# A change to a kernel

A Trainium2 kernel in Tile. Each change is traced through the code before it is run; then its result is given, and at the end why.

## The inputs

From the reference program:

~~~python
kernel_name = 'mk_gnn_ffn_d1_gnn_r16_0338d9'
~~~

The reference program's inputs, by name, type and shape:

~~~text
x: float32 [625, 768]
src: int32 [20000]
dst: int32 [20000]
L0_gnn_W1: float32 [768, 1024]
L0_gnn_a_src1: float32 [4, 256]
L0_gnn_a_dst1: float32 [4, 256]
L0_gnn_b1: float32 [1024]
L0_gnn_g1: float32 [1024]
L0_gnn_be1: float32 [1024]
L0_gnn_Wr1: float32 [768, 1024]
L0_gnn_br1: float32 [1024]
L0_gnn_W2: float32 [1024, 768]
L0_gnn_a_src2: float32 [1, 768]
L0_gnn_a_dst2: float32 [1, 768]
L0_gnn_b2: float32 [768]
L0_gnn_g2: float32 [768]
L0_gnn_be2: float32 [768]
L0_gnn_Wr2: float32 [1024, 768]
L0_gnn_br2: float32 [768]
L0_ffn_ln1_g: float32 [768]
L0_ffn_ln1_b: float32 [768]
L0_ffn_ln2_g: float32 [768]
L0_ffn_ln2_b: float32 [768]
L0_ffn_Wq: float32 [12, 768, 64]
L0_ffn_Wk: float32 [12, 768, 64]
L0_ffn_Wv: float32 [12, 768, 64]
L0_ffn_Wp: float32 [768, 768]
L0_ffn_bp: float32 [768]
L0_ffn_Wg: float32 [768, 8]
L0_ffn_W1: float32 [8, 768, 3072]
L0_ffn_b1: float32 [8, 3072]
L0_ffn_W2: float32 [8, 3072, 768]
L0_ffn_b2: float32 [8, 768]
~~~

## The kernel

This version passes the check below. Parts that the changes do not touch are left out, as marked.

~~~python
from contextlib import ExitStack
import concourse.bass as bass
import concourse.tile as tile
from concourse import mybir
from concourse.bass import ds
from concourse.masks import make_identity
from concourse._compat import with_exitstack
F32 = mybir.dt.float32
F16 = mybir.dt.float16
BF16 = mybir.dt.bfloat16
I32 = mybir.dt.int32
U32 = mybir.dt.uint32
AF = mybir.ActivationFunctionType
OP = mybir.AluOpType
AX = mybir.AxisListType
PSUM = bass.MemoryType.PSUM
DRAM = bass.MemoryType.DRAM
N = 625
R = 125
T = N // R
D = 768
KD = D // 128
HC = 1024
KH = HC // 128
HEADS, HID = 4, 256
NE = 20000
EJ = NE // R
GJ = 8
G = EJ // GJ
SH = (N + 1) // 2
FIELD = 4096.0
PART = 16
ROUND = 12582912.0
H, HS = 12, 64
# ... lines 35 to 41 stand in the diff
NEG = -1.0e30
EPS = 1e-5
ORDER = mybir.DependencyInfo(mybir.DependencyClass.Sync, mybir.DependencyReason.DATA)
def row_bcast(v, n):
    return bass.AP(tensor=v.tensor, offset=v.offset, ap=[[0, R], [1, n]])
@with_exitstack
def gnn_moe_kernel(ctx: ExitStack, tc: tile.TileContext, p, out):
    nc = tc.nc
    const = ctx.enter_context(tc.tile_pool(name="const", bufs=1))
    keep = ctx.enter_context(tc.tile_pool(name="keep", bufs=1))
    small = ctx.enter_context(tc.tile_pool(name="small", bufs=4))
    dram = ctx.enter_context(tc.tile_pool(name="dram", bufs=1, space=DRAM))
    early = ctx.enter_context(ExitStack())
    wp = early.enter_context(tc.tile_pool(name="wp", bufs=4))
    xg = dram.tile([NR, D], F32, name="xg")
    xr = dram.tile([NR, D + 1], F32, name="xr")
    xid = keep.tile([R, T, D + 1], F32, name="xid")
    x = xid[:, :, :D]
    nc.gpsimd.iota(xid.bitcast(I32)[:, :, D:D + 1].rearrange("p t o -> p (t o)"),
                   pattern=[[R, T]], base=0, channel_multiplier=1)
# ... lines 62 to 69 left out
    ident = const.tile([128, 128], F32, name="ident")
# ... lines 71 to 75 left out
    nc.gpsimd.affine_select(before32, before32, pattern=[[1, R]], compare_op=OP.is_gt, fill=0.0,
                            base=0, channel_multiplier=-1)
    before = const.tile([R, R], BF16, name="before")
    nc.vector.tensor_copy(before, before32)
    ones = const.tile([R, R], BF16, name="ones")
    nc.vector.memset(ones, 1.0)
    idr = ident[:R, :R]
# ... lines 83 to 99 left out
    with tc.tile_pool(name="gnn", bufs=1) as gp:
        C = gp.tile([R, T, N], F32, name="C")
        yT = gp.tile([128, KD, N], F32, name="yT")
        xl = gp.tile([R, T, HC], F32, tag="xl", name="xl1")
        rows = gp.tile([R, HEADS, N], F32, tag="rows", name="rows1")
# ... lines 105 to 109 left out
        with tc.tile_pool(name="oneh", bufs=12) as op_, \
                tc.tile_pool(name="cps", bufs=1, space=PSUM) as cps_, \
                tc.tile_pool(name="pps", bufs=3, space=PSUM) as pps:
# ... lines 113 to 123 left out
            iota = etile([N], "iota", F16)
# ... lines 125 to 128 left out
            dst = etile([G, GJ], "dst")
            nc.vector.tensor_copy(dst, edges[:, 1])
            src = etile([G, GJ], "src")
# ... lines 132 to 136 left out
            past = etile([G, GJ], "past")
# ... lines 138 to 141 left out
            pt0 = pps.tile([128, 512], F32, tag="p1", name="pt0")
# ... lines 143 to 202 left out
                        tp = pps.tile([128, 4, 128], F32, tag="p1", name="tpy")
# ... lines 204 to 209 left out
                        pp = pps.tile([128, 512], F32, tag="p1", name="pp1")
# ... lines 211 to 223 left out
                    tp = pps.tile([128, 4, 128], F32, tag="p1", name="tpa1")
# ... lines 225 to 268 left out
            ptot = pps.tile([128, 512], F32, tag="p1", name="ptot")
# ... lines 270 to 288 left out
        with tc.tile_pool(name="gw", bufs=3) as gw, \
                tc.tile_pool(name="gps", bufs=3, space=PSUM) as ps:
            def turn(dst, src, k, t):
                tp = ps.tile([128, 8, 128], F32, tag="p2", name="tp")
                for i in range(k):
                    nc.tensor.transpose(tp[:, i, :R], src[:, i * 128:(i + 1) * 128], idr)
                nc.scalar.copy(dst[:, :, cols(t)], tp[:, :k, :R])
# ... lines 296 to 311 left out
                            junk = gw.tile([R, HC], F32, tag="hw", name="junk")
# ... lines 313 to 315 left out
                rows = gp.tile([R, HEADS, N], F32, tag="rows", name="rows2")
# ... lines 317 to 352 left out
            w2 = halves("w2", p["L0_gnn_W2"], KH, 384)
# ... lines 354 to 359 left out
            for t in range(T):
                agg, inv = gather_messages(t, HEADS, pieces, xl, rows, al)
                pr = ps.tile([128, 1024], F32, tag="p2", name="pr")
                for i in range(2):
                    for c in range(KD):
                        nc.tensor.matmul(pr[:R, i * 512:(i + 1) * 512], yT[:, c, cols(t)],
                                         wr1[i][:, c, :], start=(c == 0), stop=(c == KD - 1))
                hw = gw.tile([R, HC], F32, tag="hw", name="hw1")
                for h in range(HEADS):
                    c = slice(h * HID, (h + 1) * HID)
                    nc.vector.scalar_tensor_tensor(hw[:, c], agg[:R, c], inv[:, h:h + 1], b1[:, c],
                                                   op0=OP.mult, op1=OP.add)
                norm_affine(hw, hw, HC, g1, be1)
# ... lines 373 to 385 stand in the diff
            rows, al = alphas(xl, 1, D, p["L0_gnn_a_src2"], p["L0_gnn_a_dst2"])
            b2 = load_bc("bc2", p["L0_gnn_b2"], D)
            g2 = load_bc("bc3", p["L0_gnn_g2"], D)
            be2 = load_bc("bc0", p["L0_gnn_be2"], D)
            br2 = load_bc("bc1", p["L0_gnn_br2"], D)
            pieces = [[(0, 0, 384), (512, 384, 384)]]
            for t in range(T):
                agg, inv = gather_messages(t, 1, pieces, xl, rows, al)
                pr = ps.tile([128, 2, 512], F32, tag="p2", name="pr2")
# ... lines 395 to 398 left out
                hw = gw.tile([R, HC], F32, tag="hw", name="hw2")
                for i in range(2):
                    c = slice(i * 384, (i + 1) * 384)
                    nc.vector.scalar_tensor_tensor(hw[:, c], agg[:R, i * 512:i * 512 + 384],
                                                   inv[:, 0:1], b2[:, c], op0=OP.mult, op1=OP.add)
                norm_affine(hw[:, :D], hw[:, :D], D, g2, be2)
                nc.vector.tensor_add(x[:, t, :], x[:, t, :], hw[:, :D])
                nc.vector.tensor_add(x[:, t, :], x[:, t, :], br2)
                xv = x[:, t, :].rearrange("p (i c) -> p i c", i=2)
                nc.vector.tensor_add(xv, xv, pr[:R, :, :384])
    pos = [keep.tile([R, 1], I32, name=f"pos{t}") for t in range(T)]
    nblk = keep.tile([1, 1], I32, name="nblk")
# ... lines 411 to 432 stand in the diff
            nc.gpsimd.dma_start(bb, p["L0_ffn_b1"][i * E // 2:(i + 1) * E // 2, :]
                                .rearrange("e (k p) -> (e k) p", p=128))
            tb = ps.tile([128, 512], F32, tag="tp", name="tb")
            nc.tensor.transpose(tb[:, :half], bb, ident[:half, :half])
            nc.vector.tensor_copy(bT_all[:, i * E // 2:(i + 1) * E // 2, :],
                                  tb[:, :half].rearrange("p (e k) -> p e k", k=NK))
        def head_weights(name, w, which=(0, 1)):
            got = []
            for i in which:
                t_ = wp.tile([128, 3072], F32, tag="w", name=f"{name}{i}")
                v_ = t_[:, :KD * 384].rearrange("p (k n) -> p k n", k=KD)
# ... lines 444 to 449 left out
        def turn(dst, src, k, t):
            for a in range(0, k, 3):
                tp = ps.tile([128, 512], F32, tag="tp", name="tp")
                for i in range(3):
                    nc.tensor.transpose(tp[:, i * R:(i + 1) * R],
                                        src[:, (a + i) * 128:(a + i + 1) * 128], idr)
                nc.scalar.copy(dst[:, a:a + 3, cols(t)],
                               tp[:, :3 * R].rearrange("p (k t) -> p k t", k=3))
        xx = ap.tile([R, T, D], F32, name="xx")
        hT = ap.tile([128, KD, N], F32, tag="xT", name="hT")
        for t in range(T):
            mu, rs = norm_stats(x[:, t, :], D)
            nc.vector.tensor_scalar(xx[:, t, :], x[:, t, :], mu, rs, op0=OP.subtract, op1=OP.mult)
            hw = aw.tile([R, 2, N], F32, tag="e", name="h", bufs=2)
            hw = hw.rearrange("p h n -> p (h n)")[:, :D]
# ... lines 465 to 468 left out
        nc.gpsimd.affine_select(later, later, pattern=[[-1, N]], compare_op=OP.is_ge, fill=NEG,
                                base=(T - 1) * R, channel_multiplier=1)
        v = a1.tile([R, T, D], F32, name="v")
        w = head_weights("L0_ffn_Wv", p["L0_ffn_Wv"])
        for t in range(T):
            for i in range(2):
                pp = ps.tile([128, 512], F32, tag="p1", name="pv")
                for c in range(KD):
                    nc.tensor.matmul(pp[:R, :384], hT[:, c, cols(t)], w[i][:, c, :],
                                     start=(c == 0), stop=(c == KD - 1))
                (nc.scalar.copy if i else nc.vector.tensor_copy)(v[:, t, i * 384:(i + 1) * 384],
                                                                 pp[:R, :384])
        wq, wk = [], []
# ... lines 482 to 492 stand in the diff
        qk = {}
        def queries_keys(j):
            i, c0 = j // 3, (j % 3) * 128
            qk[j] = [aw.tile([128, N], F32, name=n, bufs=2) for n in ("qT", "kT")]
            for dst, w, scale in ((qk[j][0], wq[i], D ** -0.5), (qk[j][1], wk[i], 1.0)):
                for a, b in ((0, SH), (SH, N)):
                    pp = ps.tile([128, 512], F32, tag="p1", name="pq")
                    for c in range(KD):
                        nc.tensor.matmul(pp[:, :b - a], w[:, c, c0:c0 + 128], hT[:, c, a:b],
# ... lines 502 to 505 left out
        def weigh(j, t):
            n = (t + 1) * R
            if n <= 512:
                both = ps.tile([128, 2, 512], F32, tag="sc", name="sc")
                sc = [both[:R, h, :n] for h in range(2)]
            else:
                sc = [ps.tile([128, 1024], F32, tag="sc", name="sc")[:R, :n] for h in range(2)]
# ... lines 513 to 528 left out
            rd = aw.tile([R, 2, HS], F32, name="rd")
# ... lines 530 to 533 left out
            eT = aw.tile([128, 2, T, R], F32, tag="eT", name="eT", bufs=2)[:R]
            blocks = [(h, u) for h in range(2) for u in range(t + 1)]
            for k in range(0, len(blocks), 4):
                tp = ps.tile([128, 512], F32, tag="tp", name="tpe")
# ... lines 538 to 549 left out
        def mix(j, t):
            eT, rd = state.pop((j, t))
            o = ps.tile([128, 512], F32, tag="p1", name="o")
            for u in range(t + 1):
                for h in range(2):
                    c = (2 * j + h) * HS
                    nc.tensor.matmul(o[h * HS:(h + 1) * HS, :R], v[:, u, c:c + HS], eT[:, h, u, :],
                                     start=(u == 0), stop=(u == t))
            rb = ps.tile([128, 512], F32, tag="tp", name="rdT")
            nc.tensor.transpose(rb[:, :R], rd.rearrange("p h s -> p (h s)"), idr)
# ... lines 560 to 568 stand in the diff
                    nc.tensor.transpose(tp[:, i * R:(i + 1) * R],
                                        src[:, (k + i) * 128:(k + i + 1) * 128], idr)
                nc.scalar.copy(dst[:, k:k + 3, :], tp[:, :3 * R].rearrange("p (k t) -> p k t", k=3))
            return dst
        def finish(t):
            pp = ps.tile([128, 2, 512], F32, tag="sc", name="po")
            for i in range(2):
                for c in range(KD):
                    nc.tensor.matmul(pp[:R, i, :384], aT[:, c, cols(t)], wpj[i][:, c, :],
# ... lines 578 to 618 stand in the diff
            nc.vector.tensor_scalar(ohr[:, t, :], io8, rot[:, 0:1], rot[:, 1:2], op0=OP.subtract,
                                    op1=OP.is_equal)
        for _ in queries_keys(0):
            pass
        units = [(j, t) for j in range(H // 2) for t in range(T)]
        ahead = iter(())
        for i in range(len(units) + 2):
            if i < len(units):
                j, t = units[i]
                if t == 0:
                    for _ in ahead:
                        pass
                    ahead = queries_keys(j + 1) if j + 1 < H // 2 else iter(())
                weigh(j, t)
                next(ahead, None)
            if 1 <= i <= len(units):
# ... lines 635 to 902 stand in the diff
    'L0_gnn_b2', 'L0_gnn_g2', 'L0_gnn_be2', 'L0_gnn_Wr2', 'L0_gnn_br2', 'L0_ffn_ln1_g',
    'L0_ffn_ln1_b', 'L0_ffn_ln2_g', 'L0_ffn_ln2_b', 'L0_ffn_Wq', 'L0_ffn_Wk', 'L0_ffn_Wv',
    'L0_ffn_Wp', 'L0_ffn_bp', 'L0_ffn_Wg', 'L0_ffn_W1', 'L0_ffn_b1', 'L0_ffn_W2', 'L0_ffn_b2',
]
def kernel(**inputs):
    import numpy as _np
    import concourse.bacc as _bacc
# ... lines 910 to 914 left out
    for name in _INS:
        a = _np.ascontiguousarray(inputs[name])
        arrays[f"in_{name}_dram"] = a
        args[name] = nc.dram_tensor(f"in_{name}_dram", a.shape, _mybir.dt.from_np(a.dtype),
                                    kind="ExternalInput").ap()
# ... lines 920 to 924 left out
~~~

## The check

Each version is built for the chip and then run in the instruction-level simulator with its race detector on. The run must end, and the outputs must be finite and agree with the reference within bounds. A version can fail by a data race, a semaphore race, a deadlock, NaN or inf, wrong values, a read of memory that it has not written, or a refusal by the build. The simulator fills memory that was never written with NaN and refuses most reads of bytes that still belong to an earlier tile. Tile gives a tile its slot at its first write; tiles of one tag take their slots in the order in which the code first writes them, while other ready work may be reordered; a deadlock over slots is found when the kernel is built.

## Change 1, to the kernel above

~~~diff
--- before.py
+++ after.py
@@ -35,7 +35,8 @@
 E, DF = 8, 3072
 B = 128
 NS = E * 2 + N // B
-NR = 1024
+RE = 640
+NR = E * RE + B
 FC = 1024
 NFC = DF // FC
 NK = DF // 128
@@ -373,13 +374,6 @@
                 nc.vector.scalar_tensor_tensor(hw, hw, 0.0, pr[:R, :], op0=OP.max, op1=OP.add)
                 nc.vector.tensor_add(hw, hw, br1)
                 turn(h1T, hw, KH, t)
-            zt = gw.tile([128, HC], F32, tag="hw", name="zt")
-            nc.vector.memset(zt[:, :D], 0.0)
-            nc.gpsimd.iota(zt.bitcast(I32)[:, D:D + 1], pattern=[[0, 1]], base=N,
-                           channel_multiplier=0)
-            for buf, w in ((xg, D), (xr, D + 1)):
-                nc.gpsimd.dma_start(buf.rearrange("(b p) d -> p b d", p=B),
-                                    zt[:, None, :w].to_broadcast([128, buf.shape[0] // B, w]))
             wr2 = halves("wr2", p["L0_gnn_Wr2"], KH, 384)
             xl = gp.tile([R, T, HC], F32, tag="xl", name="xl2")
             project(h1T, KH, w2, 384, xl)
@@ -411,22 +405,23 @@
     table = keep.tile([1, 4, NS + 1], I32, name="table")
     first = keep.tile([1, 1], I32, name="first")
     bT_all = keep.tile([128, E, NK], F32, name="bT_all")
-    with tc.tile_pool(name="att", bufs=1) as a1, \
-            tc.tile_pool(name="aw", bufs=3) as aw, \
-            tc.tile_pool(name="rt", bufs=1) as ap, \
-            tc.tile_pool(name="aps", bufs=2, space=PSUM) as ps:
+    sx = ctx.enter_context(tc.tile_pool(name="sx", bufs=1, side="right"))
+    rt = ctx.enter_context(ExitStack())
+    ap = rt.enter_context(tc.tile_pool(name="rt", bufs=1, side="right"))
+    with tc.tile_pool(name="att", bufs=1) as a1, tc.tile_pool(name="aw", bufs=3) as aw,             tc.tile_pool(name="aps", bufs=2, space=PSUM) as ps:
         def load_v(b, v):
             nc.gpsimd.dma_start(b, row_bcast(v, D))
             return b
         l1 = a1.tile([R, 2, D], F32, tag="aT", name="l1")
         l1g = load_v(l1[:, 0, :], p["L0_ffn_ln1_g"])
         l1b = load_v(l1[:, 1, :], p["L0_ffn_ln1_b"])
-        bp, l2g, l2b = (load_v(ap.tile([R, D], F32, name=n), p["L0_ffn_" + m])
+        bp, l2g, l2b = (load_v(ap.tile([B, D], F32, tag=n, name=n)[:R], p["L0_ffn_" + m])
                         for n, m in (("bp", "bp"), ("l2g", "ln2_g"), ("l2b", "ln2_b")))
         wg = ap.tile([128, KD, E], F32, name="wg")
         nc.gpsimd.dma_start(wg, p["L0_ffn_Wg"].rearrange("(k p) e -> p k e", p=128))
-        b2e = ap.tile([E, D], F32, name="b2e")
-        nc.gpsimd.dma_start(b2e, p["L0_ffn_b2"])
+        zt = ap.tile([B, D + 1], F32, tag="zt", name="zt")
+        nc.vector.memset(zt[:, :D], 0.0)
+        nc.gpsimd.iota(zt.bitcast(I32)[:, D:D + 1], pattern=[[0, 1]], base=N, channel_multiplier=0)
         half = E * NK // 2
         for i in range(2):
             bb = aw.tile([half, 128], F32, name="bb", bufs=2)
@@ -482,11 +477,19 @@
         for i in range(2):
             wq.append(head_weights("L0_ffn_Wq", p["L0_ffn_Wq"], (i,))[0])
             wk.append(head_weights("L0_ffn_Wk", p["L0_ffn_Wk"], (i,))[0])
+        sp_order = ExitStack()
+        sp_order.enter_context(tc.manual_schedule(engines={mybir.EngineType.SP}))
         wpj = []
         for i in range(2):
             wpj.append(a1.tile([128, KD, 384], F32, name=f"wpj{i}"))
             nc.sync.dma_start(wpj[i], p["L0_ffn_Wp"][:, i * 384:(i + 1) * 384]
                               .rearrange("(k p) n -> p k n", p=128))
+        nb = NR // B
+        for buf, w in ((xg, D), (xr, D + 1)):
+            v_ = buf.rearrange("(p b) d -> p b d", b=nb)
+            for b in range(0, nb, 8):
+                n = min(8, nb - b)
+                nc.sync.dma_start(v_[:, b:b + n, :], zt[:, None, :w].to_broadcast([B, n, w]))
         h2 = ap.tile([R, T, D], F32, tag="xT", name="h2")
         lg = ap.tile([R, T, E], F32, name="lg")
         aT = a1.tile([128, KD, N], F32, tag="aT", name="aT")
@@ -560,9 +563,7 @@
             rdT = aw.tile([128, R], F32, name="rdT", bufs=2)
             nc.scalar.copy(rdT, rb[:, :R])
             nc.vector.tensor_mul(aT[:, j, cols(t)], o[:, :R], rdT)
-        def tile_turned(src, name):
-            dst = aw.tile([128, 2, T, R], F32, tag="eT", name=name, bufs=2)
-            dst = dst.rearrange("p h u t -> p (h u) t")[:, :KD, :]
+        def tile_turned(src, dst):
             for k in range(0, KD, 3):
                 tp = ps.tile([128, 512], F32, tag="tp", name="tp")
                 for i in range(3):
@@ -578,41 +579,61 @@
                                      start=(c == 0), stop=(c == KD - 1))
             xv = xx[:, t, :].rearrange("p (i c) -> p i c", i=2)
             nc.vector.tensor_add(xv, xv, pp[:R, :, :384])
-            nc.vector.tensor_add(xx[:, t, :], xx[:, t, :], bp)
             norm_affine(h2[:, t, :], xx[:, t, :], D, l2g, l2b)
         def gate(t):
-            h2T = tile_turned(h2[:, t, :], "h2T")
+            h2T = ap.tile([128, KD, R], F32, name="h2T")
+            tile_turned(h2[:, t, :], h2T)
             pl = ps.tile([128, 512], F32, tag="p1", name="pl")
             for c in range(KD):
                 nc.tensor.matmul(pl[:R, :E], h2T[:, c, :], wg[:, c, :],
                                  start=(c == 0), stop=(c == KD - 1))
             nc.vector.tensor_copy(lg[:, t, :], pl[:R, :E])
         ef = ap.tile([R, T], F32, name="ef")
-        oh = ap.tile([R, T, E], F32, name="oh")
+        oh = ap.tile([R, T, E], BF16, name="oh")
         ohr = ap.tile([R, T, E], BF16, name="ohr")
         io8 = ap.tile([R, E], F32, name="io8")
         nc.gpsimd.iota(io8, pattern=[[1, E]], base=0, channel_multiplier=0,
                        allow_small_or_imprecise_dtypes=True)
-        down8 = ap.tile([R, E], F32, name="down8")
-        nc.gpsimd.iota(down8, pattern=[[-1, E]], base=E, channel_multiplier=0,
-                       allow_small_or_imprecise_dtypes=True)
         origin = ap.tile([R, 1], F32, name="origin")
+        def best(a):
+            mx = small.tile([R, 8], F32, name="mx")
+            nc.vector.max(mx, a)
+            mi = small.tile([R, 8], U32, name="mi")
+            nc.vector.max_index(mi, mx, a)
+            return mi[:, 0:1]
         def choose(t):
-            mx = small.tile([R, 8], F32, name="mx")
-            nc.vector.max(mx, lg[:, t, :])
-            mi = small.tile([R, 8], U32, name="mi")
-            nc.vector.max_index(mi, mx, lg[:, t, :])
-            nc.vector.tensor_copy(ef[:, t:t + 1], mi[:, 0:1])
+            nc.vector.tensor_copy(ef[:, t:t + 1], best(lg[:, t, :]))
+            nc.vector.tensor_scalar(oh[:, t, :], io8, ef[:, t:t + 1], None, op0=OP.is_equal)
             if t == 0:
-                ohb = ap.tile([R, E], BF16, name="ohb")
-                nc.vector.tensor_scalar(ohb, io8, ef[:, 0:1], None, op0=OP.is_equal)
                 pc = ps.tile([128, 512], F32, tag="p1", name="pc")
-                nc.tensor.matmul(pc[:R, :E], ones, ohb, start=True, stop=True)
-                key = ap.tile([R, E], F32, name="key")
-                nc.vector.scalar_tensor_tensor(key, pc[:R, :E], 0.0, down8, op0=OP.is_gt, op1=OP.mult)
-                nc.vector.tensor_reduce(origin, key, AX.X, OP.max)
-                nc.vector.tensor_scalar(origin, origin, -1.0, float(E), op0=OP.mult, op1=OP.add)
+                nc.tensor.matmul(pc[:R, :E], ones, oh[:, 0, :], start=True, stop=True)
+                c0 = small.tile([R, E], F32, name="c0")
+                nc.vector.tensor_copy(c0, pc[:R, :E])
+                nc.vector.tensor_copy(origin, best(c0))
                 nc.vector.tensor_copy(first, origin[0:1, :])
+        scatters = {}
+        def scatter(buf, src, t):
+            s = nc.gpsimd.indirect_dma_start(
+                out=buf, out_offset=bass.IndirectOffsetOnAxis(ap=pos[t], axis=0),
+                in_=src, in_offset=None)
+            for q in scatters.setdefault(id(buf), []):
+                tc.declare_no_dep(s.ins, q.ins, reason="other rows")
+            scatters[id(buf)].append(s)
+        def send(t):
+            pk = ps.tile([128, 512], F32, tag="p1", name="pk")
+            for s in range(t + 1):
+                nc.tensor.matmul(pk[:R, :E], before if s == t else ones, oh[:, s, :],
+                                 start=(s == 0), stop=(s == t))
+            rank = small.tile([R, E], F32, name="rank")
+            slot = small.tile([R, 1], F32, name="slot")
+            nc.vector.tensor_tensor_reduce(rank, pk[:R, :E], oh[:, t, :], scale=1.0, scalar=0.0,
+                                           op0=OP.mult, op1=OP.add, accum_out=slot)
+            nc.vector.scalar_tensor_tensor(pos[t], ef[:, t:t + 1], float(RE), slot, op0=OP.mult,
+                                           op1=OP.add)
+            scatter(xg, h2[:, t, :], t)
+            nc.vector.tensor_add(x[:, t, :], x[:, t, :], xx[:, t, :])
+            scatter(xr, xid[:, t, :], t)
+        def rotate(t):
             rot = small.tile([R, 2], F32, name="rot")
             nc.vector.tensor_sub(rot[:, 0:1], ef[:, t:t + 1], origin)
             nc.vector.tensor_scalar(rot[:, 1:2], rot[:, 0:1], 0.0, float(E), op0=OP.is_lt, op1=OP.mult)
@@ -635,268 +656,243 @@
                 turn_probs(*units[i - 1])
             if i >= 2:
                 j, t = units[i - 2]
+                if j == H // 2 - 1 and t:
+                    gate(t - 1)
+                    choose(t - 1)
+                    send(t - 1)
+                    rotate(t - 1)
                 mix(j, t)
+                if j == 0:
+                    nc.vector.tensor_add(xx[:, t, :], xx[:, t, :], bp)
                 if j == H // 2 - 1:
                     finish(t)
-                    if t:
-                        gate(t - 1)
-                        choose(t - 1)
-        gate(T - 1)
-        choose(T - 1)
-        pk = ps.tile([128, 1024], F32, tag="sc", name="pk")
-        for s in range(T):
-            nc.tensor.matmul(pk[:R, 512:512 + E], ones, ohr[:, s, :], start=(s == 0), stop=(s == T - 1))
-        for t in range(T):
-            for s in range(t + 1):
-                nc.tensor.matmul(pk[:R, t * E:(t + 1) * E], before if s == t else ones, ohr[:, s, :],
-                                 start=(s == 0), stop=(s == t))
-        def row8(name, n=1):
-            return ap.tile([R, n, E] if n > 1 else [R, E], F32, name=name)
-        cnt = pk[:R, 512:512 + E]
-        full, left = row8("full"), row8("left")
-        nc.vector.tensor_scalar(full, cnt, 0.5 - B / 2, 1.0 / B, op0=OP.add, op1=OP.mult)
-        nc.vector.tensor_scalar(full, full, ROUND, -ROUND, op0=OP.add, op1=OP.add)
-        nc.vector.scalar_tensor_tensor(left, full, -float(B), cnt, op0=OP.mult, op1=OP.add)
-        over = row8("over", 4)
-        for i in range(4):
-            nc.vector.tensor_scalar(over[:, i, :], left, 32.0 * i, None, op0=OP.is_gt)
-        kinds = row8("kinds", 3)
-        nc.vector.tensor_add(kinds[:, 0, :], full, over[:, 3, :])
-        nc.vector.tensor_sub(kinds[:, 1, :], over[:, 1, :], over[:, 3, :])
-        nc.vector.tensor_sub(kinds[:, 2, :], over[:, 0, :], over[:, 1, :])
-        nc.vector.tensor_add(kinds[:, 2, :], kinds[:, 2, :], over[:, 2, :])
-        nc.vector.tensor_sub(kinds[:, 2, :], kinds[:, 2, :], over[:, 3, :])
-        size = row8("size", 2)
-        nc.vector.scalar_tensor_tensor(size[:, 0, :], kinds[:, 0, :], 2.0, kinds[:, 1, :],
-                                       op0=OP.mult, op1=OP.add)
-        nc.vector.scalar_tensor_tensor(size[:, 0, :], size[:, 0, :], 2.0, kinds[:, 2, :],
-                                       op0=OP.mult, op1=OP.add)
-        nc.vector.tensor_add(size[:, 1, :], kinds[:, 0, :], kinds[:, 1, :])
-        nc.vector.tensor_add(size[:, 1, :], size[:, 1, :], kinds[:, 2, :])
-        inc = [size]
-        for i in range(3):
-            s = 1 << i
-            a = row8(f"inc{i}", 2)
-            nc.vector.tensor_copy(a[:, :, :s], inc[-1][:, :, :s])
-            nc.vector.tensor_add(a[:, :, s:], inc[-1][:, :, s:], inc[-1][:, :, :E - s])
-            inc.append(a)
-        inc = inc[-1]
-        base = row8("base", 2)
-        nc.vector.tensor_sub(base, inc, size)
-        prod = ap.tile([R, T, E], F32, name="prod")
-        nc.vector.scalar_tensor_tensor(
-            prod, base[:, None, 0, :].to_broadcast([R, T, E]), 32.0,
-            pk[:R, :T * E].rearrange("p (t e) -> p t e", t=T), op0=OP.mult, op1=OP.add)
-        nc.vector.tensor_mul(prod, prod, ohr)
-        slot = ap.tile([R, T], F32, name="slot")
-        nc.vector.tensor_reduce(slot, prod, AX.X, OP.add)
-        scatters = []
-        for t in range(T):
-            nc.vector.tensor_copy(pos[t], slot[:, t:t + 1])
-            s = nc.gpsimd.indirect_dma_start(
-                out=xg, out_offset=bass.IndirectOffsetOnAxis(ap=pos[t], axis=0),
-                in_=h2[:, t, :], in_offset=None)
-            for q in scatters:
-                tc.declare_no_dep(s.ins, q.ins, reason="other rows")
-            scatters.append(s)
-        nc.vector.tensor_copy(nblk, inc[0:1, 1, E - 1:E])
-        ios = ap.tile([1, NS, E], F32, name="ios")
-        nc.gpsimd.iota(ios, pattern=[[1, NS], [0, E]], base=0, channel_multiplier=0,
-                       allow_small_or_imprecise_dtypes=True)
-        ioe = ap.tile([1, NS, E], F32, name="ioe")
-        nc.gpsimd.iota(ioe, pattern=[[0, NS], [1, E]], base=0, channel_multiplier=0,
-                       allow_small_or_imprecise_dtypes=True)
-        sel = ap.tile([1, NS, E], F32, name="sel")
-        nc.vector.tensor_tensor(sel, inc[0:1, None, 1, :].to_broadcast([1, NS, E]), ios, op=OP.is_le)
-        tabf = ap.tile([1, 4, NS + 1], F32, name="tabf")
-        nc.vector.memset(tabf, 0.0)
-        who = ap.tile([1, NS], F32, name="who")
-        nc.vector.tensor_reduce(who, sel, AX.X, OP.add)
-        nc.vector.tensor_scalar_min(who, who, float(E - 1))
-        nc.vector.tensor_tensor(sel, ioe, who[:, :, None].to_broadcast([1, NS, E]), op=OP.is_equal)
-        mine = ap.tile([1, 4, NS], F32, name="mine")
-        for i, a in enumerate((base[0:1, 0, :], base[0:1, 1, :], kinds[0:1, 0, :], kinds[0:1, 1, :])):
-            m = ap.tile([1, NS, E], F32, name=f"mine{i}")
-            nc.vector.tensor_mul(m, sel, a[:, None, :].to_broadcast([1, NS, E]))
-            nc.vector.tensor_reduce(mine[:, i, :], m, AX.X, OP.add)
-        unit, begin, wides, has64 = (mine[:, i, :] for i in range(4))
-        loc = ap.tile([1, 4, NS], F32, name="loc")
-        nc.vector.tensor_sub(loc[:, 0, :], ios[:, :, 0], begin)
-        nc.vector.tensor_scalar(tabf[:, 1, 1:NS], loc[:, 0, 1:], 0.0, None, op0=OP.is_equal)
-        nc.vector.tensor_sub(loc[:, 1, :], loc[:, 0, :], wides)
-        nc.vector.scalar_tensor_tensor(loc[:, 2, :], loc[:, 1, :], 0.0, has64, op0=OP.is_equal,
-                                       op1=OP.mult)
-        nc.vector.tensor_scalar(loc[:, 3, :], loc[:, 1, :], 0.0, 2.0, op0=OP.is_ge, op1=OP.mult)
-        nc.vector.tensor_sub(tabf[:, 2, :NS], loc[:, 3, :], loc[:, 2, :])
-        nc.vector.tensor_scalar(loc[:, 1, :], loc[:, 1, :], 0.0, -2.0, op0=OP.max, op1=OP.mult)
-        nc.vector.scalar_tensor_tensor(unit, loc[:, 0, :], 4.0, unit, op0=OP.mult, op1=OP.add)
-        nc.vector.tensor_add(unit, unit, loc[:, 1, :])
-        nc.vector.tensor_scalar(tabf[:, 3, :NS], unit, float((NR - B) // 32), None, op0=OP.min)
-        nc.vector.tensor_scalar(who, who, origin[0:1, :], None, op0=OP.add)
-        nc.vector.tensor_scalar(loc[:, 2, :], who, float(E), -float(E), op0=OP.is_ge, op1=OP.mult)
-        nc.vector.tensor_add(tabf[:, 0, :NS], who, loc[:, 2, :])
-        nc.vector.tensor_copy(table, tabf)
-        for t in range(T):
-            nc.vector.tensor_scalar(oh[:, t, :], io8, ef[:, t:t + 1], None, op0=OP.is_equal)
-            pt = ps.tile([128, 512], F32, tag="p1", name="pt")
-            nc.tensor.matmul(pt[:E, :R], oh[:, t, :], idr, start=True, stop=True)
-            ohT = aw.tile([E, R], F32, name="ohT")
-            nc.vector.tensor_copy(ohT, pt[:E, :R])
-            pb = ps.tile([128, 2, 512], F32, tag="sc", name="pb")
-            for i in range(2):
-                nc.tensor.matmul(pb[:R, i, :384], ohT, b2e[:, i * 384:(i + 1) * 384],
-                                 start=True, stop=True)
-            nc.vector.tensor_add(x[:, t, :], x[:, t, :], xx[:, t, :])
-            xv = x[:, t, :].rearrange("p (i c) -> p i c", i=2)
-            nc.vector.tensor_add(xv, xv, pb[:R, :, :384])
-        scatters = []
-        for t in range(T):
-            s = nc.gpsimd.indirect_dma_start(
-                out=xr, out_offset=bass.IndirectOffsetOnAxis(ap=pos[t], axis=0),
-                in_=xid[:, t, :], in_offset=None)
-            for q in scatters:
-                tc.declare_no_dep(s.ins, q.ins, reason="other rows")
-            scatters.append(s)
     early.close()
-    W1, W2 = p["L0_ffn_W1"], p["L0_ffn_W2"]
-    with tc.tile_pool(name="ew", bufs=1, reuse_waits="tile") as ew, \
-            tc.tile_pool(name="mw", bufs=2, reuse_waits="tile") as mw, \
-            tc.tile_pool(name="mps", bufs=2, space=PSUM, reuse_waits="tile") as ps:
-        order = [(0, 0), (0, 1), (1, 0), (0, 2), (1, 1), (1, 2)]
-        w1, w2 = [None] * NFC, [None] * NFC
-        for l, c in order:
-            (w2 if l else w1)[c] = ew.tile([128, FC // 128, D] if l else [128, KD, FC], F32,
-                                           name=f"ew{l}_{c}")
-        def load_weights(e, **cond):
-            for l, c in order:
-                if l:
-                    for k in range(0, FC // 128, 4):
-                        nc.sync.dma_start(
-                            w2[c][:, k:k + 4, :],
-                            W2[ds(e, 1), c * FC + k * 128:c * FC + (k + 4) * 128, :]
-                            .rearrange("o (k p) d -> p (o k) d", p=128), **cond)
-                else:
-                    for k in range(0, KD, 3):
-                        nc.sync.dma_start(
-                            w1[c][:, k:k + 3, :],
-                            W1[ds(e, 1), k * 128:(k + 3) * 128, c * FC:(c + 1) * FC]
-                            .rearrange("o (k p) f -> p (o k) f", p=128), **cond)
-        load_weights(nc.values_load(first[0:1, 0:1], engines=[mybir.EngineType.SP], min_val=0,
-                                    max_val=E - 1))
-        xb = ew.tile([B, D], F32, name="xb")
-        xbT = ew.tile([128, KD, B], F32, name="xbT")
-        def turn_block():
-            for k0, k1 in ((0, 4), (4, KD)):
-                tp = ps.tile([128, 4, 128], F32, tag="tp", name="tpx")
-                for k in range(k0, k1):
-                    nc.tensor.transpose(tp[:, k - k0, :], xb[:, k * 128:(k + 1) * 128], ident)
-                got = nc.vector.tensor_copy(xbT[:, k0:k1, :], tp[:, :k1 - k0, :])
-            return got
-        first_rows = nc.scalar.dma_start(xb, xg[:B, :])
-        first_turned = turn_block()
-        n_blk = nc.values_load(nblk[0:1, 0:1], min_val=1, max_val=NS)
-        with tc.For_i(0, n_blk, 1, iteration_sync="reg_based") as i:
-            e = nc.values_load(table[0:1, 0, ds(i, 1)], min_val=0, max_val=E - 1)
-            new = nc.values_load(table[0:1, 1, ds(i, 1)], min_val=0, max_val=1)
-            kind = nc.values_load(table[0:1, 2, ds(i, 1)], min_val=0, max_val=2)
-            pool = [mybir.EngineType.Pool]
-            row = nc.values_load(table[0:1, 3, ds(i, 1)], engines=pool, min_val=0,
-                                 max_val=(NR - B) // 32)
-            row_next = nc.values_load(table[0:1, 3, ds(i + 1, 1)], engines=pool, min_val=0,
-                                      max_val=(NR - B) // 32)
-            load_weights(e, cond=new)
-            nc.gpsimd.dma_start(xb, xg[ds(row_next * 32, B), :])
-            rb = mw.tile([B, D + 1], F32, name="rb")
-            nc.gpsimd.dma_start(rb, xr[ds(row * 32, B), :])
-            bT = mw.tile([128, NK], F32, name="bT")
-            s = nc.vector.tensor_copy(bT, bT_all[:, ds(e, 1), :].rearrange("p o k -> p (o k)"))
-            tc.add_manual_dep(s.ins, first_rows.ins.name, ORDER)
-            idx = mw.tile([B, 1], I32, name="idx")
-            nc.vector.tensor_copy(idx, rb.bitcast(I32)[:, D:D + 1])
-            py = ps.tile([128, 2, 512], F32, name="py", bufs=1)
-            yo = mw.tile([B, D], F32, name="yo")
-            yv = yo.rearrange("p (i c) -> p i c", i=2)
-            rv = rb[:, :D].rearrange("p (i c) -> p i c", i=2)
-            def turned(ph, n=512):
-                hb = mw.tile([128, 512], F32, name="hb")
-                nc.vector.tensor_copy(hb[:, :n], ph[:, :n])
-                return hb
-            def relu(hbT, hb, cols, n=4):
-                tp = ps.tile([128, 4, 128], F32, tag="tp", name="tph")
-                for k in range(n):
-                    nc.tensor.transpose(tp[:, k, :], hb[:, k * 128:(k + 1) * 128], ident)
-                for k, a, b, f in cols:
-                    nc.scalar.activation(hbT[:, k, a:b], tp[:, k, a:b], AF.Relu, bias=bT[:, f:f + 1])
-            def pipelined(n, first, second):
-                hb = first(0)
-                for c in range(n):
-                    nxt = first(c + 1) if c + 1 < n else None
-                    if c == n - 2:
-                        turn_block()
-                    second(c, hb)
-                    hb = nxt
-            def put(n):
-                s = nc.gpsimd.indirect_dma_start(
-                    out=out, out_offset=bass.IndirectOffsetOnAxis(ap=idx[:n], axis=0),
-                    in_=yo[:n], in_offset=None, bounds_check=N - 1, oob_is_err=False)
-                tc.add_manual_dep(s.ins, first_turned.ins.name, ORDER)
-            with tc.If(kind == 0) as cmp:
-                def first_(c):
-                    ph = ps.tile([128, 512], F32, tag="ph", name="phw")
-                    w, o = w1[c // 2], (c % 2) * 512
-                    for k in range(KD):
-                        nc.tensor.matmul(ph, xbT[:, k, :], w[:, k, o:o + 512],
-                                         start=(k == 0), stop=(k == KD - 1))
-                    return turned(ph)
-                def second(c, hb):
-                    hbT = mw.tile([128, 4, 128], F32, name="hbT")
-                    relu(hbT, hb, [(k, 0, B, 4 * c + k) for k in range(4)])
-                    for k in range(4):
-                        for i in range(2):
-                            nc.tensor.matmul(py[:, i, :384], hbT[:, k, :],
-                                             w2[c // 2][:, 4 * (c % 2) + k, i * 384:(i + 1) * 384],
-                                             start=(c == 0 and k == 0),
-                                             stop=(c == 2 * NFC - 1 and k == 3))
-                pipelined(2 * NFC, first_, second)
-                nc.vector.tensor_add(yv, rv, py[:, :, :384])
-                put(B)
-            def narrow(M):
-                P = B // M
-                C = FC // P
-                def first_(c):
-                    ph = ps.tile([128, 512], F32, tag="ph", name="phn")
-                    for k in range(KD):
-                        for g in range(P):
-                            nc.tensor.matmul(ph[g * M:(g + 1) * M, :C], xbT[:, k, :M],
-                                             w1[c][:, k, g * C:(g + 1) * C],
-                                             start=(k == 0), stop=(k == KD - 1))
-                    return turned(ph, C)
-                def second(c, hb):
-                    hbT = mw.tile([128, 4, 128], F32, name="hbT")
-                    n = C // 128
-                    relu(hbT, hb, [(k, g * M, (g + 1) * M, 8 * c + n * g + k)
-                                   for k in range(n) for g in range(P)], n)
-                    for k in range(n):
-                        for i in range(2):
-                            for g in range(P):
-                                nc.tensor.matmul(py[g * M:(g + 1) * M, i, :384],
-                                                 hbT[:, k, g * M:(g + 1) * M],
-                                                 w2[c][:, n * g + k, i * 384:(i + 1) * 384],
-                                                 start=(c == 0 and k == 0),
-                                                 stop=(c == NFC - 1 and k == n - 1))
-                pipelined(NFC, first_, second)
-                part = mw.tile([M, P - 1, 2, 384], F32, tag="part", name="part", bufs=1)
-                for g in range(1, P):
-                    nc.scalar.copy(part[:, g - 1], py[g * M:(g + 1) * M, :, :384])
-                nc.vector.tensor_add(yv[:M], rv[:M], py[:M, :, :384])
-                for g in range(1, P):
-                    nc.vector.tensor_add(yv[:M], yv[:M], part[:, g - 1])
-                put(M)
-            with cmp.Else():
-                with tc.If(kind == 1) as cmp2:
-                    narrow(64)
-                with cmp2.Else():
-                    narrow(32)
+    W1, W2, b2 = p["L0_ffn_W1"], p["L0_ffn_W2"], p["L0_ffn_b2"]
+    pool, SP, DVE = mybir.EngineType.Pool, mybir.EngineType.SP, mybir.EngineType.DVE
+    first_e = nc.values_load(first[0:1, 0:1], engines=[SP, pool, DVE], min_val=0, max_val=E - 1)
+    w1, w2 = [None] * NFC, [None] * NFC
+    def piece(ew, l, c):
+        (w2 if l else w1)[c] = ew.tile([128, FC // 128, D] if l else [128, KD, FC], F32,
+                                       name=f"ew{l}_{c}")
+    def load_piece(e, l, c, **cond):
+        if l:
+            for k in range(0, FC // 128, 4):
+                nc.sync.dma_start(
+                    w2[c][:, k:k + 4, :],
+                    W2[ds(e, 1), c * FC + k * 128:c * FC + (k + 4) * 128, :]
+                    .rearrange("o (k p) d -> p (o k) d", p=128), **cond)
+        else:
+            for k in range(0, KD, 3):
+                nc.sync.dma_start(
+                    w1[c][:, k:k + 3, :],
+                    W1[ds(e, 1), k * 128:(k + 3) * 128, c * FC:(c + 1) * FC]
+                    .rearrange("o (k p) f -> p (o k) f", p=128), **cond)
+    def load_bias(e, **cond):
+        nc.sync.dma_start(b2b, b2[ds(e, 1), :].to_broadcast([B, D]), **cond)
+    ewa = ctx.enter_context(tc.tile_pool(name="ewa", bufs=1, reuse_waits="tile"))
+    mw = ctx.enter_context(tc.tile_pool(name="mw", bufs=2, reuse_waits="tile"))
+    ps = ctx.enter_context(tc.tile_pool(name="rps", bufs=1, space=PSUM, reuse_waits="tile"))
+    sp = ctx.enter_context(tc.tile_pool(name="sps", bufs=2, space=PSUM, reuse_waits="tile"))
+    piece(ewa, 0, 0)
+    piece(ewa, 1, 0)
+    load_piece(first_e, 0, 0)
+    load_piece(first_e, 1, 0)
+    b2b = mw.tile([B, D], F32, name="b2b", bufs=1)
+    load_bias(first_e)
+    def turn_block(dst, src):
+        for k0, k1 in ((0, 4), (4, KD)):
+            tp = sp.tile([128, 4, 128], F32, tag="tp", name="tpx")
+            for k in range(k0, k1):
+                nc.tensor.transpose(tp[:, k - k0, :], src[:, k * 128:(k + 1) * 128], ident)
+            got = nc.vector.tensor_copy(dst[:, k0:k1, :], tp[:, :k1 - k0, :])
+        return got
+    def sums_so_far(row):
+        rb = mw.tile([B, D + 1], F32, name="rb")
+        nc.gpsimd.dma_start(rb, xr[ds(row, B), :])
+        return rb
+    def biases(e):
+        bT = mw.tile([128, NK], F32, name="bT")
+        return bT, nc.vector.tensor_copy(bT, bT_all[:, ds(e, 1), :].rearrange("p o k -> p (o k)"))
+    def run_step(M, xT, turn_next, bT, rb, after=None):
+        P = B // M
+        C = 512 if P == 1 else FC // P
+        n = DF // (C * P)
+        K = C // 128
+        py = sp.tile([128, 2, 512], F32, name="py", bufs=1)
+        hb, hbT = {}, {}
+        def into(c):
+            ph = sp.tile([128, 512], F32, name="ph")
+            w, o = (w1[c // 2], (c % 2) * C) if P == 1 else (w1[c], 0)
+            for k in range(KD):
+                for g in range(P):
+                    nc.tensor.matmul(ph[g * M:(g + 1) * M, :C], xT[:, k, :M],
+                                     w[:, k, o + g * C:o + (g + 1) * C],
+                                     start=(k == 0), stop=(k == KD - 1))
+            hb[c] = mw.tile([128, 512], F32, name="hb")
+            nc.vector.tensor_copy(hb[c][:, :C], ph[:, :C])
+        def turn(c):
+            tp = sp.tile([128, 4, 128], F32, tag="tp", name="tph")
+            for k in range(K):
+                nc.tensor.transpose(tp[:, k, :], hb[c][:, k * 128:(k + 1) * 128], ident)
+            hbT[c] = mw.tile([128, 4, 128], F32, name="hbT")
+            for k in range(K):
+                for g in range(P):
+                    f, r = c * P * K + g * K + k, slice(g * M, (g + 1) * M)
+                    nc.scalar.activation(hbT[c][:, k, r], tp[:, k, r], AF.Relu, bias=bT[:, f:f + 1])
+        def out_of(c):
+            w, o = (w2[c // 2], (c % 2) * K) if P == 1 else (w2[c], 0)
+            for k in range(K):
+                for i in range(2):
+                    for g in range(P):
+                        nc.tensor.matmul(py[g * M:(g + 1) * M, i, :384],
+                                         hbT[c][:, k, g * M:(g + 1) * M],
+                                         w[:, o + g * K + k, i * 384:(i + 1) * 384],
+                                         start=(c == 0 and k == 0), stop=(c == n - 1 and k == K - 1))
+        got = None
+        with tc.manual_schedule(engines={mybir.EngineType.PE}):
+            into(0)
+            into(1)
+            turn(0)
+            for c in range(n):
+                if c + 2 < n:
+                    into(c + 2)
+                elif c + 2 == n:
+                    got = turn_next()
+                if c + 1 < n:
+                    turn(c + 1)
+                out_of(c)
+        idx = mw.tile([B, 1], I32, name="idx")
+        nc.vector.tensor_copy(idx[:M], rb.bitcast(I32)[:M, D:D + 1])
+        yo = mw.tile([B, D], F32, name="yo")
+        nc.vector.tensor_add(yo[:M], rb[:M, :D], b2b[:M])
+        yv = yo.rearrange("p (i c) -> p i c", i=2)[:M]
+        for g in range(P):
+            nc.vector.tensor_add(yv, yv, py[g * M:(g + 1) * M, :, :384])
+        s = nc.gpsimd.indirect_dma_start(
+            out=out, out_offset=bass.IndirectOffsetOnAxis(ap=idx[:M], axis=0),
+            in_=yo[:M], in_offset=None, bounds_check=N - 1, oob_is_err=False)
+        if after is not None:
+            tc.add_manual_dep(s.ins, after.ins.name, ORDER)
+        return got
+    xa = sx.tile([B, D], F32, name="xa")
+    nc.gpsimd.dma_start(xa, xg[ds(first_e * RE, B), :])
+    ra = sums_so_far(first_e * RE)
+    xaT = sx.tile([128, KD, B], F32, name="xaT")
+    turn_block(xaT, xa)
+    gate(T - 1)
+    choose(T - 1)
+    send(T - 1)
+    rotate(T - 1)
+    pc = ps.tile([128, 512], F32, tag="p1", name="cnt")
+    for i, n in ((0, T), (1, T - 1)):
+        for s in range(n):
+            nc.tensor.matmul(pc[:1, i * E:(i + 1) * E], ones[:, :1], ohr[:, s, :], start=(s == 0),
+                             stop=(s == n - 1))
+    def row8(name, *shape):
+        return ap.tile([1, *shape], F32, name=name)
+    done = row8("done", 1)
+    nc.vector.tensor_scalar(done, pc[:1, E:E + 1], float(B), None, op0=OP.min)
+    cnt = row8("cnt", E)
+    nc.vector.tensor_copy(cnt, pc[:1, :E])
+    nc.vector.tensor_sub(cnt[:, 0:1], cnt[:, 0:1], done)
+    kinds = row8("kinds", 4, E)
+    units, n128, n64, n32 = (kinds[:, i, :] for i in range(4))
+    nc.vector.tensor_scalar(units, cnt, 1.0 / 32, 31.0 / 64, op0=OP.mult, op1=OP.add)
+    nc.vector.tensor_scalar(units, units, ROUND, -ROUND, op0=OP.add, op1=OP.add)
+    nc.vector.tensor_scalar(n128, units, 0.25, -0.375, op0=OP.mult, op1=OP.add)
+    nc.vector.tensor_scalar(n128, n128, ROUND, -ROUND, op0=OP.add, op1=OP.add)
+    rest = row8("rest", E)
+    nc.vector.scalar_tensor_tensor(rest, n128, -4.0, units, op0=OP.mult, op1=OP.add)
+    nc.vector.tensor_scalar(n64, rest, 1.5, None, op0=OP.is_gt)
+    nc.vector.scalar_tensor_tensor(n32, n64, -2.0, rest, op0=OP.mult, op1=OP.add)
+    size = row8("size", E)
+    nc.vector.tensor_add(size, n128, n64)
+    nc.vector.tensor_add(size, size, n32)
+    inc = [size]
+    for i in range(3):
+        s = 1 << i
+        a = row8(f"inc{i}", E)
+        nc.vector.tensor_copy(a[:, :s], inc[-1][:, :s])
+        nc.vector.tensor_add(a[:, s:], inc[-1][:, s:], inc[-1][:, :E - s])
+        inc.append(a)
+    inc = inc[-1]
+    base = row8("base", E)
+    nc.vector.tensor_sub(base, inc, size)
+    nc.vector.tensor_copy(nblk, inc[:, E - 1:E])
+    ios = row8("ios", NS, E)
+    nc.gpsimd.iota(ios, pattern=[[1, NS], [0, E]], base=0, channel_multiplier=0,
+                   allow_small_or_imprecise_dtypes=True)
+    ioe = row8("ioe", NS, E)
+    nc.gpsimd.iota(ioe, pattern=[[0, NS], [1, E]], base=0, channel_multiplier=0,
+                   allow_small_or_imprecise_dtypes=True)
+    sel = row8("sel", NS, E)
+    nc.vector.tensor_tensor(sel, inc[:, None, :].to_broadcast([1, NS, E]), ios, op=OP.is_le)
+    tabf = row8("tabf", 4, NS + 1)
+    nc.vector.memset(tabf, 0.0)
+    who = row8("who", NS)
+    nc.vector.tensor_reduce(who, sel, AX.X, OP.add)
+    nc.vector.tensor_scalar_min(who, who, float(E - 1))
+    nc.vector.tensor_tensor(sel, ioe, who[:, :, None].to_broadcast([1, NS, E]), op=OP.is_equal)
+    mine = row8("mine", 3, NS)
+    for i, a in enumerate((base, n128, n64)):
+        m = row8(f"mine{i}", NS, E)
+        nc.vector.tensor_mul(m, sel, a[:, None, :].to_broadcast([1, NS, E]))
+        nc.vector.tensor_reduce(mine[:, i, :], m, AX.X, OP.add)
+    begin, wides, has64 = (mine[:, i, :] for i in range(3))
+    loc = row8("loc", 4, NS)
+    at, past, u, w_ = (loc[:, i, :] for i in range(4))
+    nc.vector.tensor_sub(at, ios[:, :, 0], begin)
+    nc.vector.tensor_scalar(u, who, 0.0, None, op0=OP.is_gt)
+    nc.vector.scalar_tensor_tensor(tabf[:, 1, :NS], at, 0.0, u, op0=OP.is_equal, op1=OP.mult)
+    nc.vector.tensor_sub(past, at, wides)
+    nc.vector.scalar_tensor_tensor(u, past, 0.0, has64, op0=OP.is_equal, op1=OP.mult)
+    nc.vector.tensor_scalar(w_, past, 0.0, 2.0, op0=OP.is_ge, op1=OP.mult)
+    nc.vector.tensor_sub(tabf[:, 2, :NS], w_, u)
+    nc.vector.tensor_scalar(w_, past, 0.0, -64.0, op0=OP.max, op1=OP.mult)
+    nc.vector.scalar_tensor_tensor(at, at, float(B), w_, op0=OP.mult, op1=OP.add)
+    nc.vector.tensor_scalar(u, who, 0.0, None, op0=OP.is_equal)
+    nc.vector.scalar_tensor_tensor(at, u, done, at, op0=OP.mult, op1=OP.add)
+    nc.vector.tensor_scalar(who, who, origin[0:1, :], None, op0=OP.add)
+    nc.vector.tensor_scalar(u, who, float(E), -float(E), op0=OP.is_ge, op1=OP.mult)
+    nc.vector.tensor_add(who, who, u)
+    nc.vector.tensor_copy(tabf[:, 0, :NS], who)
+    nc.vector.scalar_tensor_tensor(at, who, float(RE), at, op0=OP.mult, op1=OP.add)
+    nc.vector.tensor_scalar(tabf[:, 3, :NS], at, float(NR - B), None, op0=OP.min)
+    nc.vector.tensor_copy(table, tabf)
+    rt.close()
+    ewb = ctx.enter_context(tc.tile_pool(name="ewb", bufs=1, reuse_waits="tile"))
+    for l, c in ((0, 1), (1, 1), (0, 2), (1, 2)):
+        piece(ewb, l, c)
+        load_piece(first_e, l, c)
+    xb = ewb.tile([B, D], F32, name="xb")
+    xbT = ewb.tile([128, KD, B], F32, name="xbT")
+    row_0 = nc.values_load(table[0:1, 3, 0:1], engines=[pool], min_val=0, max_val=NR - B)
+    first_rows = nc.gpsimd.dma_start(xb, xg[ds(row_0, B), :])
+    bT, _ = biases(first_e)
+    first_turned = run_step(B, xaT, lambda: turn_block(xbT, xb), bT, ra)
+    n_blk = nc.values_load(nblk[0:1, 0:1], min_val=1, max_val=NS)
+    sp_order.close()
+    with tc.For_i(0, n_blk, 1, iteration_sync="reg_based") as i:
+        e = nc.values_load(table[0:1, 0, ds(i, 1)], min_val=0, max_val=E - 1)
+        new = nc.values_load(table[0:1, 1, ds(i, 1)], min_val=0, max_val=1)
+        kind = nc.values_load(table[0:1, 2, ds(i, 1)], min_val=0, max_val=2)
+        row = nc.values_load(table[0:1, 3, ds(i, 1)], engines=[pool], min_val=0, max_val=NR - B)
+        row_next = nc.values_load(table[0:1, 3, ds(i + 1, 1)], engines=[pool], min_val=0,
+                                  max_val=NR - B)
+        for l, c in ((0, 0), (0, 1), (1, 0), (0, 2), (1, 1), (1, 2)):
+            load_piece(e, l, c, cond=new)
+        load_bias(e, cond=new)
+        nc.gpsimd.dma_start(xb, xg[ds(row_next, B), :])
+        rb = sums_so_far(row)
+        bT, s = biases(e)
+        tc.add_manual_dep(s.ins, first_rows.ins.name, ORDER)
+        with tc.If(kind == 0) as cmp:
+            run_step(B, xbT, lambda: turn_block(xbT, xb), bT, rb, first_turned)
+        with cmp.Else():
+            with tc.If(kind == 1) as cmp2:
+                run_step(64, xbT, lambda: turn_block(xbT, xb), bT, rb, first_turned)
+            with cmp2.Else():
+                run_step(32, xbT, lambda: turn_block(xbT, xb), bT, rb, first_turned)
 _INS = [
     'x', 'src', 'dst', 'L0_gnn_W1', 'L0_gnn_a_src1', 'L0_gnn_a_dst1', 'L0_gnn_b1', 'L0_gnn_g1',
     'L0_gnn_be1', 'L0_gnn_Wr1', 'L0_gnn_br1', 'L0_gnn_W2', 'L0_gnn_a_src2', 'L0_gnn_a_dst2',
~~~

### Trace

1. Hunks in order.
- Constants: `RE = 640`, `NR = 5248`; `xg` and `xr` grow.
- The zero fill leaves the GNN phase.
- `sx` and `rt` open on the right side and outlive `att`, `aw`, `aps`.
- `b2e` goes; `zt` moves to `rt`.
- Manual SP order; `xg` and `xr` are filled from `nc.sync`.
- `tile_turned` takes `dst`; `h2T` gets its own tag; `oh` becomes BF16; `best`, `send`, `rotate` are new.
- The `bp` add moves to `j == 0`; routing of tile t-1 precedes `mix`.
- New pools `ewa`, `rps`, `sps`, `ewb`; `run_step`; one step before the loop; a new table.

2. Fill. `nb = 41`; b runs 0, 8, …, 40, with n = 1 on the last trip, so all 5248 rows are written. `memset` writes `zt[:, :D]` and `iota` writes column D with N, both before the DMAs. Padding rows carry id 625, which `bounds_check=N - 1` drops.

3. `send`. `pk` counts earlier tokens per expert, `slot` picks the token's own rank, and `pos = ef*640 + slot` is at most 7·640+624 = 5104. Rows are unique, so `declare_no_dep` is sound. `pk` is the only PSUM input of the reduce, and `rank` and `slot` are F32. Is `xx[:, t]` final when added to `x`? `finish(t)` ran one trip earlier and `bp` went in at j = 0, so yes. `choose(0)` writes `origin` before `rotate(0)` reads it.

4. Closures after the `with`. `gate(4)`, `choose(4)`, `send(4)` resolve `ps` to `rps`. Their SBUF tiles (`h2`, `wg`, `h2T`, `lg`, `oh`, `io8`) are in `rt` or `small`, open until `rt.close()`. `finish(4)`, the last reader of `aT` and `wpj`, ran inside the block. PSUM: `rps` holds tp 1 + p1 1; `sps` holds tp 2 + py 2 + ph 2. That is 8 banks of 8.

5. Early step. `xa` and `ra` read rows `first_e*640` to +128, at most 4608. They are traced after the scatters of tiles 0 to 3 and before `send(4)`, which writes the same DRAM tiles; no `declare_no_dep` names these reads. Rows that tile 4 will fill still hold id N and are dropped. `done = min(count over tiles 0..3, 128)` is the number of rows served, and `u*done` shifts that expert's later rows by it.

6. The `cnt` tile. Two groups share bank and quadrant: columns 0:8 (s = 0..4), then 8:16 (s = 0..3). The Trainium skill, "PSUM — Partial Sum Buffer", says a start clears the written-bits of the bank's quadrant but not the data, and that matmuls complete in program order. Could the second start pass the first group's s = 4, which needs `rotate(4)`? Both groups write one PSUM tile and are traced one after the other. In that order the first group is closed and its sums survive.

7. Table arithmetic. `units`: cnt 0 → 0.484 → 0; 1 → 0.516 → 1; 32 → 1; 33 → 2. `n128`: units 3 → 0.375 → 0; 4 → 1; 7 → 1. For cnt = 80: units 3, n64 = 1, n32 = 1. Slot 0 has past 0, kind 1, row +0; slot 1 has past 1, kind 2, row 128−64 = +64. Steps number at most 4+16 = NS. `new` is set where `at == 0` and `who > 0`, so an exhausted first expert reloads weights and `b2b` at slot 0. Rows are clamped to 5120, and `tabf[:, 3, NS]` is 0 from the memset.

8. `run_step` shapes. M = 128: C 512, n 6, K 4. M = 64: C 512, n 3, K 4. M = 32: C 256, n 3, K 2. `f = c*P*K + g*K + k` equals the old `4*c+k` and `8*c+n*g+k`; its last value is 23. The g groups write different quadrants.

9. Slots under the manual PE order, two each of ph, hb, tp, hbT. `into(2)` needs ph0, freed by the copy to hb0; hb2 needs hb0, freed by `turn(0)`, already issued. `turn(2)` needs hbT0, freed by `out_of(0)`, earlier in the order. At c = n−2 `turn_next` takes two tp tiles; the tp of `turn(n-2)` drains into an hbT slot freed by `out_of(n-4)`. It overwrites `xbT` only after `into(n-1)`, issued at c = n−3. No cycle forms.

10. `tensor_add(yv, yv, py[g*M:(g+1)*M, :, :384])` replaces the `part` copies, with starts 0 and up to 96. The Trainium skill, "VectorE: DVE Perf Modes", states that the refusal and the hang concern SBUF inputs starting apart. Here one input is SBUF and one PSUM. VectorE is the only reader of `py`. `idx[:M]` and `yo[:M]` are written over the range the scatter reads.

11. SP order: `wpj`, fills, `first_e`, `ewa` pieces, `b2b`, `ewb` pieces, `n_blk`. The `ewb` loads may wait for space from `rt`, whose last users (gate, table) need nothing later on SP. The Trainium skill does not say how a PE manual order nests in an SP one.

12. SBUF in the expert phase: `ewa` 49152 + `ewb` 104448 + `sx` 6144 + `mw` about 23900 = 183650. The old `ew` 153600 + `mw` about 30000 gave 183600, so the total is unchanged.

13. SBUF in the attention phase, tiles rounded to 32 bytes:
- `keep` 16736, `wp` 49152, `sx` 6144, printed `const` tiles 1536.
- `att`: 15008+15360+18432, plus `later` 2528 if it is [R, N] fp32 = 51328.
- `aw`: 10048+10112+10048+1536+1024+1024 = 33792.
- `rt`: 46688 + 5248 of row tiles = 51936.
- printed `small` tags: 6·128 = 768.
The sum is 211392. The Trainium skill, "SBUF — State Buffer", gives about 208 KiB usable, about 212,800 bytes, which leaves about 1,400. Growth over the passing code is about 6.5 KiB. Further `small`, `const` and `aw` tiles stand in lines left out, so the total cannot be closed; the printed tiles fit.

14. Loop entry. `xb` is rewritten in trip 0 after the early step's `turn_block` read it, a dependency on one tile. The two manual edges remain, now on `first_rows` and on the copy that `run_step` returns. The conditional loads of `w1`, `w2`, `b2b` are traced before their readers in the same trip.

15. Weighing. No printed line gives a certain fault. The first thing met is the build, where step 13 leaves under 2 KiB, so a refusal for space is the leading alternative. An ordering fault at loop entry or in the `cnt` bank is possible but less likely. The riskiest new access is the early read of `xg` and `xr` ahead of tile 4's scatter. It is closed by `send(T - 1)` being traced after it with its dependency intact, and by `done` accounting for the rows served. The forecast is a pass, held with modest confidence.

Verdict before the run: it passes the check (chance of passing: 50 in 100).

### Result

The version passed the check.

## Why change 1 passed

A near version deadlocked:

~~~text
DeadlockException: Deadlock detected!
Tile h2T_6080 (needed by I-6085, InstTensorCopy from kernel.py::572) is waiting for a slot of tag 'eT' of pool 'aw' (bufs=2); all of that tag's slots are held by eT_6014, eT_6068.
Tile rdT_6137 (needed by I-6138, InstMatmult from kernel.py::562) is waiting for a slot of tag 'tp' of pool 'aps' (bufs=2); all of that tag's slots are held by tp_6081, tp_6086.
Tile rd_6181 (needed by I-6182, InstReciprocal from kernel.py::533) is waiting for a slot of tag 'rd' (without tag= or offset=, a tile's tag is its name) of pool 'aw' (bufs=3); all of that tag's slots are held by rd_5977, rd_6012, rd_6066.
[cut]
~~~

From that version to this one:

~~~diff
--- before.py
+++ after.py
@@ -582,9 +582,5 @@
             norm_affine(h2[:, t, :], xx[:, t, :], D, l2g, l2b)
         def gate(t):
-            if t < T - 1:
-                h2T = aw.tile([128, 2, T, R], F32, tag="eT", name="h2T", bufs=2)
-                h2T = h2T.rearrange("p h u t -> p (h u) t")[:, :KD, :]
-            else:
-                h2T = ap.tile([128, KD, R], F32, name="h2T")
+            h2T = ap.tile([128, KD, R], F32, name="h2T")
             tile_turned(h2[:, t, :], h2T)
             pl = ps.tile([128, 512], F32, tag="p1", name="pl")
~~~

The weak place is the move of `gate(t - 1)` ahead of `mix(j, t)`. By then two `eT` tiles are likely unmixed, those of units i−2 and i−1 (the `turn_probs` header is left out), and that tag has `bufs=2`.

In the near version `h2T` shared the tag. The message shows h2T_6080 waiting on 'eT', held by eT_6014 and eT_6068. The `tp` tiles of `tile_turned`, likely tp_6081 and tp_6086, cannot drain into `h2T`, so rdT_6137 of `mix` gets no 'tp' slot. The message also shows all three `rd` slots held.

The `eT` slots are freed by the matmuls of `mix` into `o`. The deciding rule is the check's: tiles of one tag are first written in code order. `o` has tag "p1" and follows `pl`, which reads `h2T`. That link likely closes the cycle; the message is cut before showing it.

The line `h2T = ap.tile([128, KD, R], F32, name="h2T")` breaks it. The single slot is freed by the previous gate's `pl` matmuls, which come earlier in the code. The kernel before the change also put `h2T` on "eT", but it called `gate` after `mix(j, t)`, which had freed a slot. The version was not run on a chip.

The trace in hindsight. The trace still missed the main risk: step 1 noted "`h2T` gets its own tag" and the routing moved before `mix`, but no step ran the "eT", "tp" and "p1" slots of the attention loop. Step 9 tested slots only in `run_step`, and step 15 named a different access as the riskiest. Steps 4, 5, 7 and 9 carried the forecast. Step 13 (211392 on recount) rested on left-out tiles, step 11 on unknown nesting of manual orders, and step 6 on trace order within one PSUM tile. The pass settles space and nesting for the build, and the `cnt` and loop-entry ordering for the simulator only.

To carry over. When a stage is moved earlier in a software-pipelined loop, count the live tiles of each tag it allocates at its new position. Check that the instruction that frees a slot does not need a tile that, in tag order, is written after that stage's own tiles.
